# A change to a kernel

A Trainium2 kernel in raw Bass. Each change is traced through the code before it is run; then its result is given, and at the end why.

## The inputs

From the reference program:

~~~python
kernel_name = 'mk_xattn_seq_d1_seqx_r4_994c63'
~~~

The reference program's inputs, by name, type and shape:

~~~text
x: float32 [4, 1024, 256]
ctx_1024: float32 [4, 154, 256]
L0_xattn_W_qkv: float32 [256, 768]
L0_xattn_W_self_out: float32 [256, 256]
L0_xattn_W_q: float32 [256, 256]
L0_xattn_W_kv: float32 [256, 512]
L0_xattn_W_cross_out: float32 [256, 256]
L0_xattn_W1: float32 [256, 1024]
L0_xattn_b1: float32 [1024]
L0_xattn_W2: float32 [1024, 256]
L0_xattn_b2: float32 [256]
L0_xattn_ln1_scale: float32 [256]
L0_xattn_ln1_bias: float32 [256]
L0_xattn_ln2_scale: float32 [256]
L0_xattn_ln2_bias: float32 [256]
L0_xattn_ln3_scale: float32 [256]
L0_xattn_ln3_bias: float32 [256]
~~~

## The kernel

This version passes the check below. Parts that the changes do not touch are left out, as marked.

~~~python
from contextlib import ExitStack
import concourse.bass as bass
from concourse import mybir
ALU = mybir.AluOpType
ACT = mybir.ActivationFunctionType
AX = mybir.AxisListType
F32 = mybir.dt.float32
BF16 = mybir.dt.bfloat16
F32R = mybir.dt.float32r
P = 128
EPS = 1e-6
MASKED = -1e30
# ... lines 13 to 16 left out
):
    B, L, D = x.shape
    LX = ctx_in.shape[1]
    F = w1.shape[1]
    H, DK = 16, 16
    SCALE = float(DK) ** -0.5
    KC = D // P
    FC = F // P
    HF = 512
    TT = HF // P
    NV = DK + 1
    KPX = LX // 2
    NPART = 3
# ... lines 30 to 34 left out
    MROWS = P - NPART
# ... lines 36 to 47 left out
    max_rows = dram("max_rows", (2, NPART, 32, P), BF16)
# ... lines 49 to 52 left out
    with ExitStack() as ctx:
        def sb(name, shape, dt=F32):
            return ctx.enter_context(nc.sbuf_tensor(name, shape, dt))
        def sem(name):
            return ctx.enter_context(nc.semaphore(name))
        bank = ctx.enter_context(nc.psum_tensor("bank", [P, 8, HF], F32))
# ... lines 59 to 63 left out
        with ExitStack() as early:
            def sb_early(name, shape):
                return early.enter_context(nc.sbuf_tensor(name, shape, F32R))
# ... lines 67 to 80 left out
        zeros = sb("zeros", [32, P])
# ... lines 82 to 99 left out
        nm = sb("nm", [32, 2, NPART, P], BF16)
        nmf = sb("nmf", [32, P])
        nmr = sb("nmr", [32, P])
# ... lines 103 to 106 left out
        with ExitStack() as room:
            def sb_room(name, shape, dt=F32):
                return room.enter_context(nc.sbuf_tensor(name, shape, dt))
# ... lines 110 to 114 left out
            q_st, k_st = [q for q, _ in stacks], [k for _, k in stacks]
# ... lines 116 to 122 left out
            vstx = sb_room("vstx", [KPX, 2, H, NV])
# ... lines 124 to 127 left out
        nxT_hi, nxT_lo = sb("nxT_hi", [P, 2, KC, HF], F32R), sb("nxT_lo", [P, 2, KC, HF], F32R)
# ... lines 129 to 133 left out
        w_high_a, w_low_a, w_ordered = sem("w_high_a"), sem("w_low_a"), sem("w_ordered")
# ... lines 135 to 159 left out
        A, C, E = Dense("A", False, 4), Dense("C", True, 2), Dense("E", True, 0)
        x1_stored = [sem(f"x1_stored{i}") for i in range(2)]
        v_ready, v_evac = sem("v_ready"), sem("v_evac")
        v_stored = [sem(f"v_stored{i}") for i in range(2)]
# ... lines 164 to 174 left out
        class Attention:
            def __init__(self, n, causal, kp, nkb, qp, kp_dram, v_dram, out_dram, s_banks, acc, m_banks):
# ... lines 177 to 199 left out
                for x in self.steps:
                    first, upto = upto * self.MT // whole, upto + x[3]
                    self.beside.append(range(first, upto * self.MT // whole))
                self.M0 = (len(self.beside[0]) + 1) // 2
                self.last = [max(s for s in range(self.NS) if self.steps[s][0] == hf) for hf in range(2)]
# ... lines 205 to 209 left out
                self.m_free = sem(f"{n}_m_free")
# ... lines 211 to 214 left out
                self.nm_hi = sem(f"{n}_nm_hi")
                self.nmr_done = sem(f"{n}_nmr_done")
                self.nm_mid = sem(f"{n}_nm_mid")
                self.nm_ready = sem(f"{n}_nm_ready")
                self.rows_out = [sem(f"{n}_rows_out{i}") for i in range(2)]
                self.rows_in = [sem(f"{n}_rows_in{i}") for i in range(2)]
# ... lines 221 to 228 left out
            def tile_use(self, v, n):
                if isinstance(v, int) and v == 0:
                    return n
                return (self.MT + 1) * v + n - (n < self.M0)
            def turn_use(self, v):
# ... lines 234 to 242 stand in the diff
        def order_heads(copy, dst, src, c, done):
            for k in range(KC):
                (copy)(
                    dst[:, k, P * c:P * c + P].rearrange("p (g d i) -> p g d i", g=2, d=DK),
                    src[:, k, P * c:P * c + P].rearrange("p (i g d) -> p g d i", g=2, d=DK)).then_inc(done, 1)
        def keys_of(a, w):
            return k_st[w][:, :, :].rearrange("p i t -> p (i t)")[:, 0:4 * a.nk].rearrange("p (i t) -> p i t", i=4)
        def fill_stacks(eng, w, filled):
            for st, value in ((q_st[w], 0.0), (k_st[w], ONES_BF2)):
# ... lines 252 to 263 left out
        def _(sp):
            def load_x(ph, src, b, hf):
                sp.dma_start(xt[:, hf], tokens(src, b, hf)).then_inc(ph.x_in[hf], 16)
            def load_ctx(b):
                sp.dma_start(cx[:, :, :], one(ctx_in, b).rearrange("b (k p) d -> p (b k) d", p=KPX)).then_inc(cx_in, 16)
            for s in range(4):
                sp.sem_inc(A.parts_stored[s], 16)
            for s in range(2):
                sp.sem_inc(v_stored[s], 16)
                sp.sem_inc(px_stored[s], 16)
            sp.sem_inc(vx_stored, 16)
# ... lines 275 to 285 stand in the diff
                        sp.wait_ge(A.parts_ready, 10 * b + 4 * hf + s + 1)
                        sp.dma_start(one(dst, 2 * b + s % 2).rearrange("u s p t -> p (u s) t")[:, :, HF * hf:HF * hf + HF],
                                     parts[:, s]).then_inc(A.parts_stored[s], 16)
# ... lines 289 to 294 stand in the diff
                for c in range(2):
                    sp.wait_ge(A.parts_ready, 10 * b + 8 + c + 1)
                    sp.dma_start(one(kx_parts, 2 * b + c).rearrange("u s p t -> p (u s) t"),
                                 partsx[:, c]).then_inc(px_stored[c], 16)
# ... lines 299 to 306 stand in the diff
                    for r, first, count in RUNS[side] if side in sides else ():
                        rows = one(src, u).rearrange("u s (g d i) t -> (u s) g d (i t)", g=2, d=DK)[:, w % 2]
                        rows = rows[first:first + count] if side == "k" else rows[first:first + 1].to_broadcast([count, DK, 4 * n])
                        sp.dma_start(st[w][DK * r:DK * (r + count), :, :].rearrange("p i t -> p (i t)")[:, 0:4 * n],
                                     rows).then_inc(a.stack_in[w], 16)
            def load_values(a, v0, b):
                c = v0 % 4 // 2
# ... lines 314 to 325 stand in the diff
                sp.wait_ge(v_stored[s], 16 + 16 * B)
# ... lines 327 to 339 stand in the diff
                        sp.wait_ge(a.oC_ready[hf], 1 + u + 1)
                        sp.dma_start(one(a.out_dram, u).rearrange("u p t -> p (u t)")[:, HF * hf:HF * hf + HF],
                                     oC[:, hf]).then_inc(a.oC_stored[hf], 16)
                def window(v0, b):
                    v = v0 + 4 * b
                    if v0 + 3 < 4 * B:
                        if v0:
# ... lines 347 to 353 stand in the diff
                    if v0 and v0 % 2 == 0:
                        store(v0 - 1, b)
# ... lines 356 to 362 stand in the diff
                        window(w, b)
                for hf in range(2):
                    sp.wait_ge(a.oC_stored[hf], 16 + 16 * 2)
                then()
# ... lines 367 to 371 left out
            def load_dense(ph, src, cdram, b, hf):
                load_x(ph, src, b, hf)
# ... lines 374 to 378 left out
            attention(SA, first_c)
            for s in range(2):
                sp.sem_inc(C.parts_stored[s], 16)
                sp.sem_inc(x1_stored[s], 16)
            for v in range(3):
                load_stacks(XA, v, 0, "k")
            def sums_c(b, hf, more):
                sp.wait_ge(C.xn_done, 2 + 2 * (2 * b + hf) + 2)
                sp.dma_start(tokens(x1_dram, b, hf), xn[:, hf]).then_inc(x1_stored[hf], 16)
                if more:
                    load_dense(C, x, self_ctx, b + 1, hf)
            def parts_c(b, hf):
                for c in range(2):
                    sp.wait_ge(C.parts_ready, 2 * (2 * b + hf) + c + 1)
                    sp.dma_start(one(qx_parts, 2 * b + c).rearrange("u s p t -> p (u s) t")[:, :, HF * hf:HF * hf + HF],
                                 parts[:, c]).then_inc(C.parts_stored[c], 16)
# ... lines 395 to 403 left out
            for s in range(2):
                sp.wait_ge(C.parts_stored[s], 16 + 16 * 2)
# ... lines 406 to 409 left out
            for s in range(2):
                sp.wait_ge(C.parts_stored[s], 16 + 16 * 2 * B)
# ... lines 412 to 415 left out
            def first_e():
                for hf in range(2):
                    load_x(E, x1_dram, 0, hf)
# ... lines 419 to 421 left out
            attention(XA, first_e)
            def store_e(b, left):
                for hf in range(2):
# ... lines 425 to 430 left out
                    if left:
                        load_x(E, x1_dram, b + 1, hf)
# ... lines 433 to 441 left out
        def _(pe):
            def transposes(ph, n, hf, b0):
                pe.wait_ge(ph.nx_ready, n + 1)
                for k in range(KC):
                    for t in range(TT):
                        last = pe.transpose(bank[:, b0 + k, P * t:P * t + P], nx[:, hf, t, P * k:P * k + P], ident[:, :])
                    last.then_inc(ph.tp_ready, 1)
            def project(dst, w, cols, src):
# ... lines 450 to 457 stand in the diff
                return last
            def max_tile(a, v0, b, n, ring):
                v, w = v0 + 4 * b, v0 % 4
                blocks, k0, keys, _ = a.tiles[n]
                use, m = a.tile_use(v, n), a.m_banks[a.tile_use(v0, n) % ring]
                if n == 0:
                    pe.wait_ge(a.stack_in[w], 16 * 2 * NPART * (v0 // 4 + b + 1))
                    if v0 == 3 and a is SA:
                        pe.wait_ge(st_filled, 6)
                if v0 or n >= ring:
                    pe.wait_ge(a.m_free, use - ring + 1)
                for j, (i, qb) in enumerate(divmod(x, 8) for x in blocks):
                    masked = a.causal and k0 + keys == P * (qb + 1)
                    last = pe.matmul(bank[:, m, keys * j:keys * j + keys], q_st[w][0:MROWS, i, P * qb:P * qb + P],
                                     keys_of(a, w)[0:MROWS, i, k0:k0 + keys], start=True, stop=not masked)
                    if masked:
                        last = pe.matmul(bank[:, m, keys * j + keys - P:keys * j + keys], ident_bf[:, :], causal_bf[:, :],
                                         start=False, stop=True)
                last.then_inc(a.m_ready, 1)
            def turn(a, v0, b, ring):
                v, par = v0 + 4 * b, v0 % 2
                use, m = a.turn_use(v0) + 4 * b * (a.MT + 1), a.m_banks[a.turn_use(v0) % ring]
                if a.causal:
                    pe.wait_ge(a.mxc_ready, v + 1)
                pe.wait_ge(a.m_free, use - (min(a.M0, ring - 1) if v0 < 4 * B - 1 else 0))
                src = mxc[:, par] if a.causal else mx[:, par, 0]
                pe.transpose(bank[0:32, m, 0:P], src, ident[:, :]).then_inc(a.m_ready, 1)
            def first_tiles(a, tiles, ring):
                for v, n in tiles:
                    max_tile(a, v, 0, n, ring)
                    if v == 1 and n == a.M0 - 1:
# ... lines 489 to 505 stand in the diff
                        pe.wait_ge(cxT_ready, b + 1)
                    if hf == 0 or more:
                        pe.wait_ge(A.nxT_ready, KC * n + KC)
                        transposes(A, n + 1, 1 - hf, 0)
                    pe.wait_ge(w_low_a, 2 * D // P * KC)
                    pe.wait_ge(nxT_low_a, KC * n + KC)
                    for s in range(4):
# ... lines 513 to 521 stand in the diff
                        for k in range(KC):
                            for kb in range(2):
# ... lines 524 to 543 stand in the diff
            with pe.Fori(0, B - 2) as b:
# ... lines 545 to 552 stand in the diff
                    v, w = v0 + 4 * b, v0 % 4
                    hf, kb, lo, n = a.steps[s]
                    m = a.s_banks[(4 * (a.NS * v0 + s) + i) % a.SB]
                    if s == 0 and i == 0:
                        pe.wait_ge(a.rows_in[v0 % 2], 16 * (v0 // 2 + 2 * b + 1))
                    pe.wait_ge(a.exp_done, 4 * (a.NS * v + s) + i + 1)
                    pe.matmul(bank[0:a.kp, m, 0:n], keys_of(a, w)[:, i, a.kp * kb:a.kp * kb + a.kp],
                              q_st[w][:, i, lo:lo + n], start=True, stop=True).then_inc(a.st_ready, 1)
                def weigh(v0, b, s):
                    v, w = v0 + 4 * b, v0 % 4
                    hf, kb, lo, n = a.steps[s]
                    if s == 0 and w % 2 == 0:
                        pe.wait_ge(a.v_in[w // 2], 16 * (v0 // 4 + b + 1))
                    if kb == 0:
# ... lines 567 to 571 left out
                    for i in range(4):
                        pt = (4 * (a.NS * v0 + s) + i) % NPT
                        col = 8 * NV * kb + NV * (2 * i + w % 2)
                        last = pe.matmul(bank[32 * i:32 * i + 32, a.acc[hf % a.AB], lo - HF * hf:lo - HF * hf + n],
                                         v_cur[w // 2][0:a.kp, col:col + 32],
                                         probs[0:a.kp, pt, 0:n], start=(kb == 0), stop=(s == a.last[hf]))
                    last.then_inc(a.pv_done, 1)
# ... lines 579 to 592 left out
                pe.wait_ge(a.m_free, 2 * a.MT + 1)
                sequence(pe, a, slot)
            pe.wait_ge(v_evac, 2 + 5 * B)
            pe.wait_ge(A.rest_ready, 10 + 10 * B)
            attention(SA)
            def out_project(ph, w, b, hf):
                n = 2 * b + hf
                pe.wait_ge(ph.x_in[hf], 32 * b + 32)
                for i in range(2):
                    pe.wait_ge(ph.xn_done, 2 + 2 * n + i - 1)
                    for t in range(2 * i, 2 * i + 2):
                        for k in range(KC):
                            last = pe.matmul(bank[:, i, D * (t % 2):D * (t % 2) + D], cT[:, hf, k, P * t:P * t + P], w[:, k, :],
# ... lines 606 to 628 left out
            def out_project_e(b, hf):
                n = 2 * b + hf
                pe.wait_ge(c_lo, n + 1)
                for i in range(2):
                    pe.wait_ge(E.xn_done, 2 + 2 * n + i - 1)
                    for t in range(2 * i, 2 * i + 2):
                        last = product(bank[:, i, D * (t % 2):D * (t % 2) + D],
# ... lines 636 to 638 left out
            def dense_e(b, more):
                for hf in range(2):
# ... lines 641 to 652 left out
                    for i in range(2):
                        pe.wait_ge(y_done, 2 + 2 * n + i - 1)
                        for t in range(2 * i, 2 * i + 2):
                            last = product(bank[:, 6 + i, D * (t % 2):D * (t % 2) + D],
                                           [(hT_hi[:, f, P * t:P * t + P], hT_lo[:, f, P * t:P * t + P], w2_hi[:, f, :], w2_lo[:, f, :])
                                            for f in range(FC)])
                        last.then_inc(f_ready, 1)
                        if i == 0 and (hf == 0 or more):
                            transposes(E, n + 1, 1 - hf, 2)
            pe.wait_ge(XA.acc_free, 2 + 2 * 4 * B)
            pe.wait_ge(XA.exp_done, XA.SB + 4 * 4 * B * XA.NS)
# ... lines 664 to 670 left out
        def _(act):
# ... lines 672 to 679 left out
            for dst, src in ((wso_sb, w_self_out), (wq_sb, w_q), (wco_sb, w_cross_out)):
                act.dma_start(dst[:, :, :], src.rearrange("(k p) n -> p k n", p=P)).then_inc(w_late, 16)
            act.sem_inc(v_evac, 2)
            act.sem_inc(h_evac, 2)
            act.sem_inc(SA.exp_done, SA.SB)
            act.sem_inc(XA.exp_done, XA.SB)
            def scaled(ph, i, n, hf, b0):
                for k in range(KC):
                    act.wait_ge(ph.tp_ready, 2 * n + k + 1)
                    act.activation(nxT[:, hf, k, :], bank[:, b0 + k, :], ACT.Identity, bias=lnb_sb[:, i, k:k + 1],
# ... lines 690 to 692 left out
            def high(ph, use, dst, src):
                act.wait_ge(ph.p_ready, use + 1)
                act.copy(dst, src).then_inc(ph.hi_ready, 1)
            def middle(ph, prime, use, dst, src):
                act.wait_ge(ph.rest_ready, prime + use + 1)
                act.copy(dst, src).then_inc(ph.mid_done, 1)
            def values_a(b, hf, i):
# ... lines 700 to 706 stand in the diff
                act.copy(nxT_hi[:, hf, k, :], nxT[:, hf, k, :]).then_inc(nxT_high_a, 1)
            def dense_a(b, more):
                for hf in range(2):
                    n = 2 * b + hf
                    ahead = hf == 0 or more
                    for s in range(4):
                        act.wait_ge(A.parts_stored[s], 16 * n + 16)
                        high(A, 10 * b + 4 * hf + s, parts[:, s, 0, :], bank[:, 2 + s % 2, :])
                        if s == 0 and ahead:
                            scaled(A, 0, n + 1, 1 - hf, 0)
                        if s:
# ... lines 718 to 723 stand in the diff
                    middle(A, 10, 10 * b + 4 * hf + 3, parts[:, 3, 1, :], rest[:, 3])
# ... lines 725 to 733 stand in the diff
                for c in range(2):
                    middle(A, 10, 10 * b + 8 + c, partsx[:, c, 1, :], restx[:, c])
# ... lines 736 to 742 stand in the diff
            for k in range(KC):
                act.copy(wv_hi[:, k, :], wqkv_sb[:, k, 2 * D:3 * D]).then_inc(w_high_a, 1)
            scaled(A, 0, 0, 0, 0)
            for k in range(KC):
                tokens_high(0, 0, k)
            for c in range(2):
                order_heads(act.copy, wkx_hi, wkv_sb, c, w_high_a)
            for k in range(KC):
                act.copy(wvx_hi[:, k, :], wkv_sb[:, k, D:2 * D]).then_inc(w_high_a, 1)
            with act.Fori(0, B - 1) as b:
                dense_a(b, True)
            dense_a(B - 1, False)
            for dst, src in ((w1_sb, w1), (w2_sb, w2)):
                act.dma_start(dst[:, :, :], src.rearrange("(k p) n -> p k n", p=P)).then_inc(w_ffn, 16)
            def attention(a):
                def slot(q, b):
# ... lines 759 to 764 left out
                    act.wait_ge(a.pv_done, step + 1)
                    for i in range(4):
                        act.wait_ge(a.st_ready, 4 * step + i + 1)
                        use = 4 * (a.NS * v0 + s) + i
                        act.activation(probs[0:a.kp, use % NPT, 0:n], bank[0:a.kp, a.s_banks[use % a.SB], 0:n], ACT.Exp,
                                       scale=SCALE).then_inc(a.exp_done, 1)
                sequence(act, a, slot)
            attention(SA)
            with act.Fori(0, B) as b:
                for hf in range(2):
                    n = 2 * b + hf
                    scaled(C, 1, n, hf, 2)
                    for c in range(2):
                        act.wait_ge(C.parts_stored[c], 16 * n + 16)
                        high(C, 2 * n + c, parts[:, c, 0, :], bank[:, 4 + c, :])
                    for c in range(2):
                        middle(C, 2, 2 * n + c, parts[:, c, 1, :], rest[:, c])
            attention(XA)
            def context_high(b, hf):
                act.wait_ge(c_in[hf], 16 * b + 16)
                act.copy(cT_hi[:, hf], cT[:, hf]).then_inc(c_hi, 1)
            def scaled_e(n, hf):
                scaled(E, 2, n, hf, 2)
                for k in range(KC):
                    act.wait_ge(E.nxT_ready, 2 * n + k + 1)
                    act.copy(nxT_hi[:, hf, k, :], nxT[:, hf, k, :]).then_inc(nxT_high, 1)
            def dense_e(b, more):
                for hf in range(2):
                    n = 2 * b + hf
                    for f in range(FC):
                        act.wait_ge(h_ready, FC * n + f + 1)
                        act.wait_ge(h_lo, FC * n + f + 1)
                        act.activation(hT[:, f % HRING, :], bank[:, 4 + f % 2, :], ACT.Relu, bias=b1_sb[:, f:f + 1]).then_inc(h_evac, 1)
                        if f == 1 and (hf == 0 or more):
                            context_high(b + hf, 1 - hf)
                    if hf == 0 or more:
# ... lines 801 to 807 left out
        def _(dve):
            fill_stacks(dve, 0, ones_ok)
            dve.memset(vst[:, :, :, :, DK:NV].rearrange("p a t h e -> p (a t h) e"), 1.0).then_inc(ones_ok, 1)
            dve.memset(vstx[:, :, :, DK:NV].rearrange("p k h e -> p (k h) e"), 1.0).then_inc(ones_ok, 1)
# ... lines 812 to 822 left out
            def moments(ph, src, n, hf):
                for t in range(TT):
                    last = dve.bn_stats(stats[:, hf, t, :], src[:, hf, t, :])
                last.then_inc(ph.stat_done, 1)
                dve.wait_ge(ph.stat_done, n + 1)
                dve.sem_inc(ph.stat_seen, 1)
                for t in range(TT):
                    last = dve.bn_aggr(mv[:, hf, t, :], stats[:, hf, t, :])
                last.then_inc(ph.var_ready, 1)
            def normalize(ph, src, n, hf):
                dve.wait_ge(ph.rstd_ready, n + 1)
                for t in range(TT):
                    last = dve.tensor_scalar(nx[:, hf, t, :], src[:, hf, t, :], mv[:, hf, t, 0:1], rstd[:, hf, t:t + 1],
                                             ALU.subtract, ALU.mult)
                last.then_inc(ph.nx_ready, 1)
            def split(ph, use, dst, src, hi):
                dve.wait_ge(ph.hi_ready, use + 1)
                dve.tensor_tensor(dst, src, hi, ALU.subtract).then_inc(ph.rest_ready, 1)
            def max_tile(a, v0, b, n, ring):
                v, par = v0 + 4 * b, v0 % 2
                blocks, _, keys, part = a.tiles[n]
                use, m = a.tile_use(v, n), a.m_banks[a.tile_use(v0, n) % ring]
                dve.wait_ge(a.m_ready, use + 1)
                dve.tensor_reduce(mx[:, par, part, blocks.start:blocks[-1] + 1:blocks.step],
                                  bank[:, m, 0:len(blocks) * keys].rearrange("p (q k) -> p q k", k=keys), AX.X, ALU.max
                                  ).then_inc(a.m_free, 1)
                if a.causal and n == a.MT - 1:
                    dve.wait_ge(a.m_free, use + 1)
                    dve.tensor_tensor(mxc[:, par], mx[:, par, 0], mx[:, par, 1], ALU.max).then_inc(a.mxc_ready, 1)
            def negate(a, v0, b, ring):
                v = v0 + 4 * b
                use, m = a.turn_use(v0) + 4 * b * (a.MT + 1), a.m_banks[a.turn_use(v0) % ring]
                if v0:
                    dve.wait_ge(a.nm_ready, v)
                dve.wait_ge(a.m_ready, use + 1)
                dve.tensor_scalar(nmf[:, :], bank[0:32, m, 0:P], -1.0, None, ALU.mult).then_inc(a.m_free, 1)
            def first_tiles(a, tiles, ring):
                for v, n in tiles:
                    max_tile(a, v, 0, n, ring)
                    if v == 1 and n == a.M0 - 1:
                        negate(a, 0, 0, ring)
            def moments_a(b, hf):
                dve.wait_ge(A.x_in[hf], 16 * b + 16)
                moments(A, xt, 2 * b + hf, hf)
            def tokens_low(n, hf, k):
                dve.wait_ge(nxT_high_a, KC * n + k + 1)
                dve.tensor_tensor(nxT_lo[:, hf, k, :], nxT[:, hf, k, :], nxT_hi[:, hf, k, :].bitcast(F32),
                                  ALU.subtract).then_inc(nxT_low_a, 1)
# ... lines 871 to 893 stand in the diff
                moments_a(0, hf)
                normalize(A, xt, hf, hf)
            for k in range(KC):
# ... lines 897 to 904 stand in the diff
                    dve.wait_ge(a.oN_done, 2 + 2 * v + hf - 1)
                    dve.wait_ge(a.pv_done, PROBS_STEPS + a.NS * v + a.last[hf] + 1)
                    dve.transpose(oT[:, hf].rearrange("p c d -> p (c d)"), bank[:, a.acc[hf % a.AB], :]).then_inc(a.acc_free, 1)
                def invert(v0, b, hf):
                    n = 2 * (v0 + 4 * b) + hf
                    dve.wait_ge(a.acc_free, 2 + n + 1)
                    dve.reciprocal(rs[:, hf, :], oT[:, hf, :, DK]).then_inc(a.rs_done, 1)
# ... lines 912 to 916 left out
                def slot(q, b):
# ... lines 918 to 920 left out
                    if a is XA and v0 == 4 * B - 2 and s in (1, 2):
# ... lines 922 to 928 left out
                    for hf in range(2):
                        v1, s1 = divmod(q - LAG, a.NS)
                        if 0 <= v1 < 4 * B and s1 == a.last[hf]:
                            turn_sums(v1, b, hf)
                        v1, s1 = divmod(q - TAIL, a.NS)
                        if v1 >= 0 and v1 % 2 and s1 == a.last[hf]:
# ... lines 935 to 944 left out
            def weights_split(w, hi, lo, n):
                dve.tensor_copy(hi[:, :, :], w[:, :, :]).then_inc(w_high, 1)
                dve.wait_ge(w_high, n)
                dve.tensor_tensor(lo[:, :, :], w[:, :, :], hi[:, :, :].bitcast(F32), ALU.subtract).then_inc(w_low, 1)
            attention(SA)
            def residual(ph, b, hf, per=16):
                n = 2 * b + hf
                dve.wait_ge(ph.x_in[hf], per * b + per)
                for i in range(2):
                    dve.wait_ge(ph.o_ready, 2 * n + i + 1)
                    dve.tensor_tensor(xn[:, hf, 2 * i:2 * i + 2, :], xt[:, hf, 2 * i:2 * i + 2, :],
                                      bank[:, i, :].rearrange("p (t d) -> p t d", t=2), ALU.add).then_inc(ph.xn_done, 1)
# ... lines 957 to 985 left out
            def scaled_low(n, hf):
                for k in range(KC):
                    dve.wait_ge(nxT_high, 2 * n + k + 1)
                    dve.tensor_tensor(nxT_lo[:, hf, k, :], nxT[:, hf, k, :], nxT_hi[:, hf, k, :].bitcast(F32),
                                      ALU.subtract).then_inc(nxT_low, 1)
# ... lines 991 to 993 left out
            def dense_e(b, more):
                for hf in range(2):
# ... lines 996 to 1006 left out
                    for i in range(2):
                        dve.wait_ge(f_ready, 2 * n + i + 1)
                        dve.tensor_tensor(xn[:, hf, 2 * i:2 * i + 2, :], xt[:, hf, 2 * i:2 * i + 2, :],
                                          bank[:, 6 + i, :].rearrange("p (t d) -> p t d", t=2), ALU.add).then_inc(y_done, 1)
            for hf in range(2):
                dve.wait_ge(XA.oC_stored[hf], 16 + 16 * 2 * B)
# ... lines 1013 to 1020 left out
        def _(pool):
# ... lines 1022 to 1028 left out
            pool.memset(zeros[:, :], 0.0).then_inc(pool_const, 1)
# ... lines 1030 to 1035 left out
            def deviation(ph, n, hf):
                pool.wait_ge(ph.var_ready, n + 1)
                pool.tensor_tensor(veps[:, hf, :], mv[:, hf, :, 1], eps_sb[:, :], ALU.add).then_inc(ph.eps_done, 1)
                pool.wait_ge(ph.eps_done, n + 1)
                pool.tensor_tensor(rstd[:, hf, :], veps[:, hf, :], minus_half[:, :], ALU.pow).then_inc(ph.rstd_ready, 1)
# ... lines 1041 to 1052 stand in the diff
                pool.wait_ge(w_high_a, use + 1)
                pool.tensor_tensor(lo, raw, hi.bitcast(F32), ALU.subtract).then_inc(w_low_a, 1)
            def heads_low(lo, raw, hi, c, use):
                for k in range(KC):
                    weights_low(lo[:, k, P * c:P * c + P].rearrange("p (g d i) -> p g d i", g=2, d=DK),
                                raw[:, k, P * c:P * c + P].rearrange("p (i g d) -> p g d i", g=2, d=DK),
                                hi[:, k, P * c:P * c + P].rearrange("p (g d i) -> p g d i", g=2, d=DK), use + k)
# ... lines 1060 to 1063 left out
            for k in range(KC):
                weights_low(wv_lo[:, k, :], wqkv_sb[:, k, 2 * D:3 * D], wv_hi[:, k, :], KC * 4 + k)
            for c in range(2):
                heads_low(wkx_lo, wkv_sb, wkx_hi, c, KC * (5 + c))
            for k in range(KC):
                weights_low(wvx_lo[:, k, :], wkv_sb[:, k, D:2 * D], wvx_hi[:, k, :], KC * 7 + k)
            pool.wait_ge(w_low_a, KC * 8)
            fill_stacks(pool, 2, st_filled)
            pool.wait_ge(st_filled, 4)
            with pool.Fori(0, B - 1) as b:
                dense_a(b, True)
            dense_a(B - 1, False)
            pool.wait_ge(A.parts_ready, 10 * B)
            pool.wait_ge(v_evac, 2 + 5 * B)
# ... lines 1078 to 1082 left out
            for a in (SA, XA):
                pool.sem_inc(a.oN_done, 2)
            def attention(a):
                def mask(v0, b, s):
                    for p in range(2):
                        use = 4 * (a.NS * v0 + s) + 2 * p
                        pool.wait_ge(a.exp_done, a.SB + use + 2 + 4 * b * 4 * a.NS)
                        pool.sem_inc(a.exp_seen, 1)
# ... lines 1091 to 1108 stand in the diff
                        pool.wait_ge(a.oC_ready[hf], 1 + u)
                    pool.wait_ge(a.rs_done, 2 * v + hf + 1)
                    pool.tensor_tensor(oN[:, hf, :, DK * g:DK * g + DK], oT[:, hf, :, 0:DK],
                                       rs[:, hf, :].unsqueeze(2).to_broadcast([P, 16, DK]), ALU.mult).then_inc(a.oN_done, 1)
                def slot(q, b):
                    v0, s = q // a.NS, q % a.NS
                    for hf in range(2):
                        v1, s1 = divmod(q - LAG, a.NS)
                        if 0 <= v1 < 4 * B and s1 == a.last[hf]:
                            divide(v1, b, hf)
# ... lines 1119 to 1126 stand in the diff
                for hf in range(2):
                    n = 2 * b + hf
                    if more:
                        deviation(C, n + 2, hf)
# ... lines 1131 to 1137 left out
            attention(XA)
            pool.wait_ge(w_late, 16 * 4)
            def ahead_e(n, hf):
                deviation(E, n, hf)
                pool.wait_ge(E.xn_done, 2 + 2 * n + 2)
                pool.tensor_tensor(xt[:, hf], xn[:, hf], b2_sb[:, :].unsqueeze(1).to_broadcast([P, TT, D]),
                                   ALU.add).then_inc(xb_ready, 1)
            def dense_e(b, more):
                for hf in range(2):
                    n = 2 * b + hf
                    for f in range(FC):
                        pool.wait_ge(h_hi, FC * n + f + 1)
                        pool.tensor_tensor(hT_lo[:, f, :], hT[:, f % HRING, :], hT_hi[:, f, :].bitcast(F32), ALU.subtract).then_inc(h_lo, 1)
                    if hf == 0 or more:
# ... lines 1152 to 1177 left out
~~~

## The check

Each version is built for the chip and then run in the instruction-level simulator with its race detector on. The run must end, and the outputs must be finite and agree with the reference within bounds. A version can fail by a data race, a semaphore race, a deadlock, NaN or inf, wrong values, a read of memory that it has not written, or a refusal by the build. The simulator fills memory that was never written with NaN and refuses most reads of bytes that still belong to an earlier tile.

## Change 1, to the kernel above

~~~diff
--- before.py
+++ after.py
@@ -234,9 +234,11 @@
                 return (self.MT + 1) * (v + 1) - 1 + self.M0 * (v < 4 * B - 1)
         SA = Attention("S", True, P, L // P, q_parts, k_parts, v_aug, self_ctx, [0, 1, 2], [3], [4, 5, 6, 7])
         XA = Attention("X", False, KPX, 2, qx_parts, kx_parts, vx_aug, cross_ctx, [0, 1, 2, 3], [4], [5, 6, 7])
-        EARLY_BANKS = 2
-        early_slots = [[], [], []] + [
-            [(x // SA.MT, x % SA.MT) for x in range(2 * SA.MT * i // 21, 2 * SA.MT * (i + 1) // 21)] for i in range(21)]
+        EARLY_BANKS, EARLY_SLOTS, EARLY_FROM = 3, 12, 6
+        n_slots = 4 * EARLY_SLOTS - EARLY_FROM
+        early_slots = [[]] * EARLY_FROM + [
+            [(x // SA.MT, x % SA.MT) for x in range(2 * SA.MT * i // n_slots, 2 * SA.MT * (i + 1) // n_slots)]
+            for i in range(n_slots)]
         LAG = 2
         TAIL = LAG + 1
         PROBS_STEPS = NPT // 4
@@ -275,11 +277,7 @@
             for hf in range(2):
                 load_x(A, x, 0, hf)
             load_ctx(0)
-            def store_a(b, more):
-                if more:
-                    for hf in range(2):
-                        sp.wait_ge(A.nx_ready, 2 * b + hf + 1)
-                        load_x(A, x, b + 1, hf)
+            def store_a(b, more, ahead, then=None):
                 for hf in range(2):
                     for s in range(4):
                         dst = (q_parts, k_parts)[s // 2]
@@ -289,6 +287,11 @@
                     sp.wait_ge(v_evac, 2 + 5 * b + 2 * hf + 2)
                     sp.dma_start(tokens(v_aug, b, hf),
                                  vst[:, hf].rearrange("p t h e -> p t (h e)")).then_inc(v_stored[hf], 16)
+                    if ahead:
+                        sp.wait_ge(A.nx_ready, 2 * b + 2 + hf + 1)
+                        load_x(A, x, b + 2, hf)
+                    if then and hf == 0:
+                        then()
                 if more:
                     sp.wait_ge(ctp_ready, b + 1)
                     load_ctx(b + 1)
@@ -299,8 +302,11 @@
                 sp.wait_ge(v_evac, 2 + 5 * b + 5)
                 sp.dma_start(one(vx_aug, b).rearrange("b (k p) e -> p (b k) e", p=KPX),
                              vstx[:, :].rearrange("p k h e -> p k (h e)")).then_inc(vx_stored, 16)
+            for hf in range(2):
+                sp.wait_ge(A.nx_ready, hf + 1)
+                load_x(A, x, 1, hf)
             with sp.Fori(0, B - 2) as b:
-                store_a(b, True)
+                store_a(b, True, True)
             def load_stacks(a, v0, b, sides="qk"):
                 w, u = v0 % 4, v0 // 2 + 2 * b
                 for side, st, src, n in (("q", q_st, a.q_dram, L), ("k", k_st, a.k_dram, a.nk)):
@@ -314,12 +320,19 @@
                 sp.dma_start(v_cur[c][0:a.kp, 0:a.nkb * 8 * NV].rearrange("p (k e) -> p k e", k=a.nkb),
                              one(a.v_dram, v0 // 4 + b).rearrange("b (k p) (c e) -> p (b k) c e", p=a.kp, c=2)[:, :, c]
                              ).then_inc(a.v_in[c], 16)
+            def rows(a, v0, b):
+                v, par = v0 + 4 * b, v0 % 2
+                sp.wait_ge(a.nm_ready, v + 1)
+                sp.dma_start(max_rows[par].rearrange("s r t -> r s t"), nm[:, par]).then_inc(a.rows_out[par], 16)
+                sp.wait_ge(a.rows_out[par], 16 * (v0 // 2 + 2 * b + 1))
+                sp.dma_start(q_st[v0 % 4][MROWS:P, :, :],
+                             max_rows[par].rearrange("s (i q) t -> s i (q t)", i=4)).then_inc(a.rows_in[par], 16)
             for s in range(4):
                 sp.wait_ge(A.parts_stored[s], 16 + 16 * 2)
-            for v in range(3):
-                load_stacks(SA, v, 0)
-            store_a(B - 2, True)
-            store_a(B - 1, False)
+            load_stacks(SA, 0, 0)
+            store_a(B - 2, True, False, lambda: load_stacks(SA, 1, 0))
+            store_a(B - 1, False, False, lambda: rows(SA, 0, 0))
+            load_stacks(SA, 2, 0)
             for s in range(4):
                 sp.wait_ge(A.parts_stored[s], 16 + 16 * 2 * B)
             for s in range(2):
@@ -327,13 +340,6 @@
                 sp.wait_ge(px_stored[s], 16 + 16 * B)
             sp.wait_ge(vx_stored, 16 + 16 * B)
             def attention(a, then):
-                def rows(v0, b):
-                    v, par = v0 + 4 * b, v0 % 2
-                    sp.wait_ge(a.nm_ready, v + 1)
-                    sp.dma_start(max_rows[par].rearrange("s r t -> r s t"), nm[:, par]).then_inc(a.rows_out[par], 16)
-                    sp.wait_ge(a.rows_out[par], 16 * (v0 // 2 + 2 * b + 1))
-                    sp.dma_start(q_st[v0 % 4][MROWS:P, :, :],
-                                 max_rows[par].rearrange("s (i q) t -> s i (q t)", i=4)).then_inc(a.rows_in[par], 16)
                 def store(v0, b):
                     u = v0 // 2 + 2 * b
                     for hf in range(2):
@@ -347,7 +353,7 @@
                             sp.wait_ge(a.st_ready, 4 * a.NS * v)
                         load_stacks(a, v0 + 3, b)
                     if v0 + 1 < 4 * B:
-                        rows(v0 + 1, b)
+                        rows(a, v0 + 1, b)
                     if v0 + 3 < 4 * B and v0 % 2 == 0:
                         sp.wait_ge(a.pv_done, PROBS_STEPS + a.NS * v)
                         load_values(a, v0 + 3, b)
@@ -356,7 +362,8 @@
                 for hf in range(2):
                     sp.sem_inc(a.oC_stored[hf], 16)
                 load_values(a, 1, 0)
-                rows(0, 0)
+                if a is XA:
+                    rows(a, 0, 0)
                 window(0, 0)
                 with sp.Fori(0, B - 1) as b:
                     for w in range(1, 5):
@@ -450,8 +457,10 @@
                 for k in range(KC):
                     last = pe.matmul(dst, w[:, k, cols], src[:, k, :], start=(k == 0), stop=(k == KC - 1))
                 return last
-            def product(dst, terms):
+            def product(dst, terms, between=None):
                 for j, (a_hi, a_lo, b_hi, b_lo) in enumerate(terms):
+                    if between and j:
+                        between(j - 1)
                     pe.matmul(dst, a_hi, b_lo, start=(j == 0), stop=False)
                     pe.matmul(dst, a_lo, b_hi, start=False, stop=False)
                     last = pe.matmul(dst, a_hi, b_hi, start=False, stop=(j == len(terms) - 1))
@@ -489,17 +498,20 @@
                         turn(a, 0, 0, ring)
             pe.wait_ge(w_in, 16 * 9)
             pe.wait_ge(consts_ok, 3)
-            def values_a(b, hf, i):
-                pe.wait_ge(v_evac, 2 + 5 * b + ((0, -1), (1, 2))[hf][i])
+            def values_a(b, hf, i, between):
+                pe.wait_ge(v_evac, 2 + 5 * b + 2 * hf + i)
                 for t in range(2 * i, 2 * i + 2):
-                    last = product(bank[:, 6 + i, D * (t % 2):D * (t % 2) + D],
+                    last = product(bank[:, 7, D * (t % 2):D * (t % 2) + D],
                                    [(nxT_hi[:, hf, k, P * t:P * t + P], nxT_lo[:, hf, k, P * t:P * t + P], wv_hi[:, k, :],
                                      wv_lo[:, k, :]) for k in range(KC)])
+                    if t == 2 * i:
+                        between(hf, 8 + t)
                 last.then_inc(v_ready, 1)
+                between(hf, 9 + 2 * i)
             def dense_a(b, more, early=None):
                 def between(hf, j):
                     if early:
-                        first_tiles(SA, early[6 * hf + j], EARLY_BANKS)
+                        first_tiles(SA, early[EARLY_SLOTS * hf + j], EARLY_BANKS)
                 for hf in range(2):
                     n = 2 * b + hf
                     if hf:
@@ -513,9 +525,12 @@
                         use = 10 * b + 4 * hf + s
                         pe.wait_ge(A.rest_ready, 10 + use - 1)
                         product(bank[:, 2 + s % 2], [(wqk_hi[:, k, P * s:P * s + P], wqk_lo[:, k, P * s:P * s + P],
-                                                      nxT_hi[:, hf, k, :], nxT_lo[:, hf, k, :]) for k in range(KC)]
-                                ).then_inc(A.p_ready, 1)
-                        between(hf, s)
+                                                      nxT_hi[:, hf, k, :], nxT_lo[:, hf, k, :]) for k in range(KC)],
+                                lambda _, s=s: between(hf, 2 * s)).then_inc(A.p_ready, 1)
+                        between(hf, 2 * s + 1)
+                        if s == 2:
+                            pe.wait_ge(w_low_a, (2 * D // P + 1) * KC)
+                            values_a(b, hf, 0, between)
                     if hf == 0:
                         pe.wait_ge(A.nxT_ready, KC * n + 2 * KC)
                         pe.wait_ge(cx_in, 16 * b + 16)
@@ -524,20 +539,17 @@
                                 last = pe.transpose(bank[:, 0, LX * k + KPX * kb:LX * k + KPX * kb + KPX],
                                                     cx[:, kb, P * k:P * k + P], ident[0:KPX, 0:KPX])
                         last.then_inc(ctp_ready, 1)
-                    pe.wait_ge(w_low_a, (2 * D // P + 1) * KC)
-                    for i in range(2):
-                        values_a(b, hf, i)
-                        between(hf, 4 + i)
+                    values_a(b, hf, 1, between)
                 pe.wait_ge(w_low_a, (3 * D // P + 2) * KC)
                 pe.wait_ge(cxT_low, b + 1)
                 for c in range(2):
                     pe.wait_ge(A.rest_ready, 10 + 10 * b + 8 + c - 1)
                     product(bank[:, 2 + c, 0:LX], [(wkx_hi[:, k, P * c:P * c + P], wkx_lo[:, k, P * c:P * c + P],
                                                     cxT_hi[:, k, :], cxT_lo[:, k, :]) for k in range(KC)]).then_inc(A.p_ready, 1)
-                pe.wait_ge(v_evac, 2 + 5 * b + 3)
+                pe.wait_ge(v_evac, 2 + 5 * b + 4)
                 for kb in range(2):
                     ks = slice(KPX * kb, KPX * kb + KPX)
-                    last = product(bank[0:KPX, 6, D * kb:D * kb + D],
+                    last = product(bank[0:KPX, 7, D * kb:D * kb + D],
                                    [(cxT_hi[:, k, ks], cxT_lo[:, k, ks], wvx_hi[:, k, :], wvx_lo[:, k, :]) for k in range(KC)])
                 last.then_inc(v_ready, 1)
             transposes(A, 0, 0, 0)
@@ -545,8 +557,8 @@
                 dense_a(b, True)
             pe.wait_ge(ones_ok, 6)
             pe.wait_ge(st_filled, 4)
-            dense_a(B - 2, True, early_slots[:12])
-            dense_a(B - 1, False, early_slots[12:])
+            dense_a(B - 2, True, early_slots[:2 * EARLY_SLOTS])
+            dense_a(B - 1, False, early_slots[2 * EARLY_SLOTS:])
             def attention(a):
                 pe.sem_inc(a.pv_done, PROBS_STEPS)
                 def scores(v0, b, s, i):
@@ -700,7 +712,7 @@
                 act.wait_ge(v_ready, 5 * b + 2 * hf + i + 1)
                 for t in range(2 * i, 2 * i + 2):
                     last = act.copy(vst[:, hf, t, :, 0:DK],
-                                    bank[:, 6 + i, D * (t % 2):D * (t % 2) + D].rearrange("p (h d) -> p h d", d=DK))
+                                    bank[:, 7, D * (t % 2):D * (t % 2) + D].rearrange("p (h d) -> p h d", d=DK))
                 last.then_inc(v_evac, 1)
             def tokens_high(n, hf, k):
                 act.wait_ge(A.nxT_ready, KC * n + k + 1)
@@ -718,6 +730,9 @@
                             middle(A, 10, 10 * b + 4 * hf + s - 1, parts[:, s - 1, 1, :], rest[:, s - 1])
                         if s in (1, 2) and ahead:
                             tokens_high(n + 1, 1 - hf, s - 1)
+                        if s == 2:
+                            act.wait_ge(v_stored[hf], 16 * b + 16)
+                            values_a(b, hf, 0)
                     if hf == 0:
                         act.wait_ge(ctp_ready, b + 1)
                         act.copy(cxT[:, :, :], bank[:, 0, 0:KC * LX].rearrange("p (k t) -> p k t", k=KC)).then_inc(cxT_ready, 1)
@@ -725,9 +740,7 @@
                     if hf == 0:
                         act.wait_ge(cxT_ready, b + 1)
                         act.copy(cxT_hi[:, :, :], cxT[:, :, :]).then_inc(cxT_high, 1)
-                    act.wait_ge(v_stored[hf], 16 * b + 16)
-                    for i in range(2):
-                        values_a(b, hf, i)
+                    values_a(b, hf, 1)
                 for c in range(2):
                     act.wait_ge(px_stored[c], 16 * b + 16)
                     high(A, 10 * b + 8 + c, partsx[:, c, 0, :], bank[:, 2 + c, 0:LX])
@@ -736,7 +749,7 @@
                 act.wait_ge(vx_stored, 16 * b + 16)
                 act.wait_ge(v_ready, 5 * b + 5)
                 for kb in range(2):
-                    last = act.copy(vstx[:, kb, :, 0:DK], bank[0:KPX, 6, D * kb:D * kb + D].rearrange("p (h d) -> p h d", d=DK))
+                    last = act.copy(vstx[:, kb, :, 0:DK], bank[0:KPX, 7, D * kb:D * kb + D].rearrange("p (h d) -> p h d", d=DK))
                 last.then_inc(v_evac, 1)
             for c in range(4):
                 order_heads(act.copy, wqk_hi, wqkv_sb, c, w_high_a)
@@ -871,23 +884,27 @@
             def dense_a(b, more, early=None):
                 def between(hf, j):
                     if early:
-                        first_tiles(SA, early[6 * hf + j], EARLY_BANKS)
+                        first_tiles(SA, early[EARLY_SLOTS * hf + j], EARLY_BANKS)
                 for hf in range(2):
                     n = 2 * b + hf
                     for s in range(4):
+                        for j in range(2):
+                            between(hf, 2 * s + j)
                         split(A, 10 * b + 4 * hf + s, rest[:, s], bank[:, 2 + s % 2, :], parts[:, s, 0, :])
-                        if s == 0 and more:
-                            moments_a(b + 1, hf)
                         if s in (1, 2) and (hf == 0 or more):
                             tokens_low(n + 1, 1 - hf, s - 1)
-                        between(hf, s)
+                        if s == 2:
+                            if more:
+                                moments_a(b + 1, hf)
+                            for j in range(2):
+                                between(hf, 8 + j)
                     if more:
                         normalize(A, xt, n + 2, hf)
                     if hf == 0:
                         dve.wait_ge(cxT_high, b + 1)
                         dve.tensor_tensor(cxT_lo[:, :, :], cxT[:, :, :], cxT_hi[:, :, :].bitcast(F32), ALU.subtract).then_inc(cxT_low, 1)
-                    for i in range(2):
-                        between(hf, 4 + i)
+                    for j in range(2):
+                        between(hf, 10 + j)
                 for c in range(2):
                     split(A, 10 * b + 8 + c, restx[:, c], bank[:, 2 + c, 0:LX], partsx[:, c, 0, :])
             for hf in range(2):
@@ -897,8 +914,8 @@
                 tokens_low(0, 0, k)
             with dve.Fori(0, B - 2) as b:
                 dense_a(b, True)
-            dense_a(B - 2, True, early_slots[:12])
-            dense_a(B - 1, False, early_slots[12:])
+            dense_a(B - 2, True, early_slots[:2 * EARLY_SLOTS])
+            dense_a(B - 1, False, early_slots[2 * EARLY_SLOTS:])
             def attention(a):
                 def turn_sums(v0, b, hf):
                     v = v0 + 4 * b
@@ -1041,12 +1058,26 @@
             def lowest(ph, use, src, mid, low):
                 pool.wait_ge(ph.mid_done, use + 1)
                 pool.tensor_tensor(low, src, mid, ALU.subtract).then_inc(ph.parts_ready, 1)
+            def negated_parts(a, v0, b):
+                v, par = v0 + 4 * b, v0 % 2
+                if v0 >= 2:
+                    pool.wait_ge(a.rows_in[par], 16 * (v0 // 2 + 2 * b))
+                pool.wait_ge(a.m_free, a.turn_use(v0) + 4 * b * (a.MT + 1) + 1)
+                pool.tensor_tensor(nm[:, par, 0, :], nmf[:, :], zeros[:, :], ALU.add).then_inc(a.nm_hi, 1)
+                pool.wait_ge(a.nm_hi, v + 1)
+                pool.tensor_tensor(nmr[:, :], nmf[:, :], nm[:, par, 0, :], ALU.subtract).then_inc(a.nmr_done, 1)
+                pool.wait_ge(a.nmr_done, v + 1)
+                pool.tensor_tensor(nm[:, par, 1, :], nmr[:, :], zeros[:, :], ALU.add).then_inc(a.nm_mid, 1)
+                pool.wait_ge(a.nm_mid, v + 1)
+                pool.tensor_tensor(nm[:, par, 2, :], nmr[:, :], nm[:, par, 1, :], ALU.subtract).then_inc(a.nm_ready, 1)
             def dense_a(b, more):
                 for hf in range(2):
                     for s in range(4):
                         lowest(A, 10 * b + 4 * hf + s, rest[:, s], parts[:, s, 1, :], parts[:, s, 2, :])
-                        if s == 1 and more:
+                        if s == 2 and more:
                             deviation(A, 2 * (b + 1) + hf, hf)
+                    if not more and hf == 0:
+                        negated_parts(SA, 0, 0)
                 for c in range(2):
                     lowest(A, 10 * b + 8 + c, restx[:, c], partsx[:, c, 1, :], partsx[:, c, 2, :])
             def weights_low(lo, raw, hi, use):
@@ -1091,18 +1122,6 @@
                         tri = probs[:, use % NPT:use % NPT + 2, 0:P]
                         pool.affine_select(out=tri, in_=tri, compare_op=ALU.is_ge, fill=0.0, base=0,
                                            pattern=[[0, 2], [1, P]], channel_multiplier=-1).then_inc(a.mask_done, 1)
-                def negated_parts(v0, b):
-                    v, par = v0 + 4 * b, v0 % 2
-                    if v0 >= 2:
-                        pool.wait_ge(a.rows_in[par], 16 * (v0 // 2 + 2 * b))
-                    pool.wait_ge(a.m_free, a.turn_use(v0) + 4 * b * (a.MT + 1) + 1)
-                    pool.tensor_tensor(nm[:, par, 0, :], nmf[:, :], zeros[:, :], ALU.add).then_inc(a.nm_hi, 1)
-                    pool.wait_ge(a.nm_hi, v + 1)
-                    pool.tensor_tensor(nmr[:, :], nmf[:, :], nm[:, par, 0, :], ALU.subtract).then_inc(a.nmr_done, 1)
-                    pool.wait_ge(a.nmr_done, v + 1)
-                    pool.tensor_tensor(nm[:, par, 1, :], nmr[:, :], zeros[:, :], ALU.add).then_inc(a.nm_mid, 1)
-                    pool.wait_ge(a.nm_mid, v + 1)
-                    pool.tensor_tensor(nm[:, par, 2, :], nmr[:, :], nm[:, par, 1, :], ALU.subtract).then_inc(a.nm_ready, 1)
                 def divide(v0, b, hf):
                     v, g, u = v0 + 4 * b, v0 % 2, v0 // 2 + 2 * b
                     if not g:
@@ -1119,8 +1138,9 @@
                     if v0 < 4 * B and s in a.diag:
                         mask(v0, b, s)
                     if s == 0 and v0 + 1 < 4 * B:
-                        negated_parts(v0 + 1, b)
-                negated_parts(0, 0)
+                        negated_parts(a, v0 + 1, b)
+                if a is XA:
+                    negated_parts(a, 0, 0)
                 sequence(pool, a, slot)
             attention(SA)
             def dense_c(b, more):
~~~

### Trace

1. Hunks, in order.
 - Slot table: `EARLY_BANKS` goes from 2 to 3 (banks 4, 5, 6). There are 12 slots per half and 6 leading empty ones, with `n_slots` = 42.
 - SP: x loads run two batches ahead. `rows` is hoisted, and `load_stacks` and `rows` are interleaved with `store_a`.
 - SP attention: `rows(0,0)` stays only for XA.
 - PE: `product` gets `between`. `values_a` uses bank 7 only, with new `v_evac` counts. values i=0 moves after s==2, and slots move.
 - ACT: reads bank 7. values i=0 moves to s==2.
 - DVE: slots precede `split`. `moments_a` moves to s==2, with slots 8 and 9 behind it.
 - Pool: `negated_parts` is hoisted, with the first call after hf 0 of the last batch. `deviation` moves to s==2.

2. Do the new x loads match their waits? Batch 0 is loaded first and batch 1 before the loop, after `nx_ready` >= hf+1. In the loop, b=0 loads batch 2 after `nx_ready` >= 3+hf, and b=B-3 loads B-1. The call for B-2 has `ahead` False. Each half therefore gets B loads. `moments_a(b+1, hf)` waits for 16(b+1)+16, and that load was issued in `store_a(b-1)` or before the loop. Each load follows the normalize that read the previous contents, and that normalize followed the full `x_in` count. Two DMAs are therefore never in flight on one `x_in`. This holds.

3. Can SP block the chain it waits on? In `store_a(b)` at hf 0 it waits for `nx_ready` >= 2b+3. That comes from DVE's normalize after its s loop. It needs Pool's `deviation` at s==2, and that needs `moments_a(b+1, 0)` at DVE's s==2. None of these needs an SP transfer issued after that wait. `load_ctx(b)` was issued at the end of the previous batch. No cycle here.

4. Is bank 7 reused safely? Uses in batch b number 5b+0 (hf0,i0), +1 (hf0,i1), +2, +3 and +4 (context). PE waits for 2+5b+2hf+i, and for 2+5b+4 before the context. With the initial 2, each wait means that every earlier use has been evacuated. ACT's order is i=0 at s==2, i=1 at the end of the half, then the context, with `v_ready` 5b+2hf+i+1 and 5b+5. PE's order is the same. `v_stored[hf]` >= 16b+16 now stands before i=0 and so still covers i=1. The waits serialise the bank.

5. Does bank 6, now in the early ring, meet any value product? `values_a` and the context product both write 7, and ACT's reads name 7 as well. Banks 2 and 3 hold parts, and 0 and 1 hold transposes. Nothing printed uses bank 6 in the dense phase apart from the ring.

6. In which order does PE reach the slots? At each s the product calls `between(hf, 2 * s)` once (D = 256 by the 2-D weights slices and four 128-column parts, so KC = 2 and `j` is 1 once), then `between(hf, 2 * s + 1)`.
 - s=0: 0, 1. s=1: 2, 3. s=2: 4, 5.
 - Then, still inside s==2, `values_a(b, hf, 0, between)` runs. At t=0 it calls `between(hf, 8 + t)` = 8, and it ends with `between(hf, 9 + 2*i)` = 9.
 - s=3: 6, 7. After the loop, values i=1 calls 10 (8+2) and 11.
 The PE sequence is 0 to 5, 8, 9, 6, 7, 10, 11.

7. DVE's sequence: s=0 gives 0, 1. s=1 gives 2, 3. s=2 gives 4, 5 and then `between(hf, 8 + j)`, which is 8, 9. s=3 gives 6, 7. The last loop gives 10, 11. Both engines agree with each other, but neither follows the list's numeric order. Does the order matter? The tile counts are absolute: `use = a.tile_use(v, n)`, with `tile_use` returning n for v=0.

8. What lies in slots 6 to 9? The lines that build `a.tiles` are left out, so a lower bound on MT is needed. `divmod(x, 8)` gives eight query blocks for four values of i. Causal score columns come to 4·128·(1+…+8) = 18432 per stack. A tile sits in one bank of 512 fp32, so MT is at least 36 and 2·MT at least 72. With 72 over 42 slots:
 - slot 6 (i=0): range(0, 1), tile 0.
 - slot 7 (i=1): range(1, 3), tiles 1 and 2.
 - slot 8 (i=2): range(3, 5), tiles 3 and 4.
 - slot 9: range(5, 6).
 A larger MT (38, with one key count per tile, gives 76) leaves slot 6 holding at least tile 0 and slot 8 starting at 3 or later. Slots 0 to 5 are empty.

9. Running `dense_a(B-2, True, early_slots[:24])` at hf=0. After the first value product PE calls slot 8, whose first item is (0, 3).
 - The stack wait is under `if n == 0` and is skipped.
 - `if v0 or n >= ring: pe.wait_ge(a.m_free, use - ring + 1)` gives 3 >= 3, so PE waits for `m_free` >= 1.
 - No tile has been issued, so `m_ready` is 0. DVE has freed nothing.
 DVE, at the same slot, runs `dve.wait_ge(a.m_ready, use + 1)` = 4 for tile 3, before its `tensor_reduce` can increment `m_free`.

10. Could something else raise `m_free`? The printed increments are DVE's `tensor_reduce` and `negate`, both behind `m_ready` waits. An initial increment in an unseen line would contradict `n >= ring` exempting the first tiles, and also the closing `pe.wait_ge(a.m_free, 2 * a.MT + 1)`, which is exactly 2·MT tiles plus one turn. Even with a credit of 2, PE could issue only tiles 3 and 4. `m_ready` would reach 2 while DVE still wants 4. PE's next tile, 5, wants `m_free` >= 3. Both stay blocked.

11. Does the order of the other engines release them? Tile 0 is in slot 6, which PE reaches only after slot 8, in program order. ACT and Pool neither issue tiles nor increment `m_ready`. ACT stalls next: the second value product of i=0 follows slot 8 on PE, so `v_ready` never comes. SP then stalls on `v_evac`. The cycle is PE on `m_free` against DVE on `m_ready`.

12. Remaining places. `negated_parts(SA, 0, 0)` on Pool and `rows(SA, 0, 0)` on SP keep their `m_free` and `nm_ready` waits. `nm`, `nmf` and `zeros` keep their names and writers, and `zeros` is filled at Pool's start. The GpSimd operands are all in SBUF. These come later than the stall and cannot change it.

13. Weighing. The steady loop has no `early` list, so it runs with sound counts. The first batch with early tiles meets slot 8 before slots 6 and 7, although the semaphore values assume ascending tile numbers. PE waits before it issues the first early matmul, so no race or stale stack read can come first. The forecast is a hang, certain on every schedule, in batch B-2, first half.

Verdict before the run: it deadlocks (chance of passing: 3 in 100).

### Result

The version deadlocked.

~~~text
DeadlockException: Deadlock detected!
simulate(): machine quiescent with 55 timeline(s) still parked — deadlock:
  core 0 I-12161: parked on SemWait { wait: SyncWait { sync_type: semaphore, id: 127, ant_name: Some("A_mid_done"), wait_mode: sem_ge_reg, wait_value: None, wait_reg: Some("Pool_tmp_12158") }, receive_overhead_ns: 35 }
  core 0 I-1272: parked on SemWait { wait: SyncWait { sync_type: semaphore, id: 200, ant_name: Some("S_m_free"), wait_mode: sem_ge_imm, wait_value: Some(1), wait_reg: None }, receive_overhead_ns: 29 }
~~~

## Trying a fix

Step 9 found this: `S_m_free` with `wait_value: Some(1)` is PE at tile 3 in slot 8, reached before slots 6 and 7. Parked `A_mid_done` is Pool in `lowest`, downstream. PE and DVE must both number their slots in the order visited.

~~~diff
--- before.py
+++ after.py
@@ -506,7 +506,7 @@
                                      wv_lo[:, k, :]) for k in range(KC)])
                     if t == 2 * i:
-                        between(hf, 8 + t)
+                        between(hf, 6 + 2 * t)
                 last.then_inc(v_ready, 1)
-                between(hf, 9 + 2 * i)
+                between(hf, 7 + 4 * i)
             def dense_a(b, more, early=None):
                 def between(hf, j):
@@ -527,6 +527,6 @@
                         product(bank[:, 2 + s % 2], [(wqk_hi[:, k, P * s:P * s + P], wqk_lo[:, k, P * s:P * s + P],
                                                       nxT_hi[:, hf, k, :], nxT_lo[:, hf, k, :]) for k in range(KC)],
-                                lambda _, s=s: between(hf, 2 * s)).then_inc(A.p_ready, 1)
-                        between(hf, 2 * s + 1)
+                                lambda _, s=s: between(hf, 2 * (s + s // 3))).then_inc(A.p_ready, 1)
+                        between(hf, 2 * (s + s // 3) + 1)
                         if s == 2:
                             pe.wait_ge(w_low_a, (2 * D // P + 1) * KC)
@@ -890,5 +890,5 @@
                     for s in range(4):
                         for j in range(2):
-                            between(hf, 2 * s + j)
+                            between(hf, 2 * (s + s // 3) + j)
                         split(A, 10 * b + 4 * hf + s, rest[:, s], bank[:, 2 + s % 2, :], parts[:, s, 0, :])
                         if s in (1, 2) and (hf == 0 or more):
@@ -898,5 +898,5 @@
                                 moments_a(b + 1, hf)
                             for j in range(2):
-                                between(hf, 8 + j)
+                                between(hf, 6 + j)
                     if more:
                         normalize(A, xt, n + 2, hf)
~~~

Both engines now visit 0 to 5, then 6 and 7 beside the first value product, 8 and 9 at s=3, and 10 and 11 last, so tiles ascend and `use` matches the issue count. Tile 0 still waits for its stack, whose load SP issues before `store_a(B - 2, ...)`. The remaining risk is a second fault hidden by the stall, in the hoisted `rows` or `negated_parts` or in left-out lines; the printed waits show none. Chance of passing: 85 in 100.

The patched version failed with a data race.

~~~text
RaceCondition: Single-core race (core 0)
WRITE(probs) without proper synchronization with prior op READ(probs) which is Pool instruction #89, but this WRITE is only synchronized with Pool instructions through #88.
Prior Instruction I-12225 :  PL TensorTensor wait:S[A_mid_done]>=35 out=[dt.bfloat16@probs_set+1024:[[16384, 128], [1, 512]]] in=[dt.float32@probs_set+4096:[[8192, 128], [1, 512]], dt.bfloat16@probs_set+512:[[16384, 128], [1, 512]]] op=AluOpType.subtract  update:S[A_parts_ready]++1
Current Instruction I-7425 : ACT Activation wait:S[S_st_ready]>=1 out=[dt.float32@probs_set:[[8192, 128], [1, 512]]] in=[dt.float32@bank_set:[[4096, 128], [1, 512]], 0, 0.25, 0] func=ActivationFunctionType.Exp  update:S[S_exp_done]++1
~~~

### A second try, on top of the first

The deadlock is gone and a fault it hid shows. `A_mid_done` >= 35 is `lowest` with use 34 = 10·3 + 4·1 + 0: last batch, second half, s=0, reading `rest` and `parts` in the bytes of `probs`. The write is ACT's first Exp, behind `S_st_ready` >= 1. Its Pool order came through `nm_ready`, `rows` and `rows_in`. The change moved `negated_parts(SA, 0, 0)` ahead of that half, so the chain ends at Pool #88, and `rows(SA, 0, 0)` no longer follows SP's final store waits. PE's `rest_ready` and `v_evac` waits cover neither Pool nor stores. ACT must see every store of `parts` complete; each store of `parts` or `partsx` follows its `parts_ready`. The same slip likely touches `vst` and `vstx`, so their stores are awaited too.

~~~diff
--- before.py
+++ after.py
@@ -783,4 +783,10 @@
                                        scale=SCALE).then_inc(a.exp_done, 1)
                 sequence(act, a, slot)
+            for s in range(4):
+                act.wait_ge(A.parts_stored[s], 16 + 16 * 2 * B)
+            for s in range(2):
+                act.wait_ge(v_stored[s], 16 + 16 * B)
+                act.wait_ge(px_stored[s], 16 + 16 * B)
+            act.wait_ge(vx_stored, 16 + 16 * B)
             attention(SA)
             with act.Fori(0, B) as b:
~~~

The totals equal SP's own closing waits, so every counted store is complete before ACT's first Exp, and Pool's `lowest` calls precede those stores. No cycle should follow: the stores need dense-phase work and `rows(SA, 0, 0)`, none of which needs an Exp. The printed attention writes of DVE and Pool follow the Exps. A remaining overlap of reused memory in a left-out line is the main risk. Chance of passing: 82 in 100.

The patched version passed the check.

The runs confirm both causes, and together the two patches cure them; neither was run on a chip. The early tiles and early `rows` stay, but the first Exp gives up its overlap with the last stores. The message places `parts` and `rest` in the bytes of `probs`. The waits on `px_stored`, `v_stored` and `vx_stored` rest on left-out buffer placement and may over-order.

Try 1's "the printed waits show none" is false: no printed wait held the first Exp behind Pool's last `lowest` calls. Try 2's "cover neither Pool nor stores" is too wide: ACT's `act.wait_ge(A.parts_stored[s], 16 * n + 16)` already covers all but the last half's stores. "The printed attention writes of DVE and Pool follow the Exps" is false too: `tensor_reduce` into `mx` waits for `m_ready` alone, and `negated_parts` for no Exp.

## Why change 1 failed

The first rule: a wait computed from an absolute tile number needs the tiles issued in ascending order. The code's `use = a.tile_use(v, n)` sets it. Before the change both engines called `between(hf, s)` and then `between(hf, 4 + i)`, so they visited the slots in order.

The second rule: memory given to a new buffer needs an order behind every reader and writer of the old one, Pool and store DMAs included. Before the change `negated_parts(0, 0)` followed Pool's closing `pool.wait_ge(A.parts_ready, 10 * B)`. `rows(0, 0)` followed SP's closing store waits. The first scores wait for `rows_in`, so both orders reached ACT through a chain meant for row data. Moving the two calls forward kept the row dependence and dropped the order on memory.

The waits of the deadlock are real semaphore waits, so a chip would hang too; the Trainium skill's page "Debugging Trainium Hangs" names unsatisfiable waits as a usual cause (not run).

The trace in hindsight. The forecast was right, and steps 6 to 9 decided it.

Step 11 is false in "SP then stalls on `v_evac`". SP meets `sp.wait_ge(A.parts_ready, 10 * b + 4 * hf + s + 1)` first and stops at s=2, because ACT never reaches `middle` for part 2.

Step 8 bounded MT from left-out tile lines. The printed wait of 1 rules out a first tile above 3 in slot 8, so with the step's lower bound 2·MT lies between 72 and 82. Step 10 leaned on unseen lines for an initial credit; the park at 1 shows that none had arrived.

Step 12 checked that the hoisted calls keep their own waits, but not what the early `rows(SA, 0, 0)` releases: the first scores and, through them, the first Exp. The first run stopped before that call. Once the slots ascended, the next run showed the race, and the patched version passed with ACT waiting for the stores itself.

To carry over. When a change renumbers or moves interleaved work slots, write out each engine's visiting order and test it against semaphore counts computed from absolute tile numbers. Two engines that agree on an order can still deadlock if that order skips the tiles that supply the count. When a call moves forward, also list what its semaphores release and which older readers of reused memory they used to cover.
